# A change to a kernel

A Trainium2 kernel in raw Bass. Each change is traced through the code before it is run; then its result is given, and at the end why.

## The inputs

From the reference program:

~~~python
kernel_name = 'mk_seq_postln_d2_jaxref_r8_8f329f'
~~~

The reference program's inputs, by name, type and shape:

~~~text
L0_attn_x: float32 [2, 1024, 256]
L0_attn_w_qkv: float32 [256, 768]
L0_attn_w_out: float32 [256, 256]
L0_attn_ln_scale: float32 [16]
L0_attn_ln_bias: float32 [16]
L0_ffn_gate_w: float32 [2, 256]
L0_ffn_w_gate: float32 [2, 1024, 256]
L0_ffn_w_up: float32 [2, 1024, 256]
L0_ffn_w_down: float32 [2, 256, 1024]
L1_attn_Wq: float32 [256, 256]
L1_attn_bq: float32 [256]
L1_attn_Wk: float32 [256, 256]
L1_attn_bk: float32 [256]
L1_attn_Wv: float32 [256, 256]
L1_attn_bv: float32 [256]
L1_attn_Wo: float32 [256, 256]
L1_attn_bo: float32 [256]
L1_ffn_gate_w: float32 [256, 32]
L1_ffn_wg: float32 [32, 256, 96]
L1_ffn_wu: float32 [32, 256, 96]
L1_ffn_wd: float32 [32, 96, 256]
L1_ffn_sg: float32 [256, 192]
L1_ffn_su: float32 [256, 192]
L1_ffn_sd: float32 [192, 256]
~~~

## The kernel

This version passes the check below. Parts that the changes do not touch are left out, as marked.

~~~python
from contextlib import ExitStack
import numpy as np
import concourse.bass as bass
from concourse import mybir
F32 = mybir.dt.float32
F32R = mybir.dt.float32r
BF16 = mybir.dt.bfloat16
ALU = mybir.AluOpType
ACT = mybir.ActivationFunctionType
X_AXIS = mybir.AxisListType.X
XY_AXES = mybir.AxisListType.XY
P = 128
BATCH, SEQ, CH = 2, 1024, 256
TILES = SEQ // P
ALL_TILES = BATCH * TILES
KB = CH // P
BANK = 512
QCH = 512
EPS = 1e-5
WEIGHTS_AHEAD = 2
MASKED = -1e30
class Engine:
    def __init__(self, sem, one_by_one=False):
        self.sem, self.count, self.queue = sem, 0, []
        self.one_by_one = one_by_one
    def __call__(self, issue, *waits):
        if self.one_by_one and self.count:
            waits += ((self.sem, self.count),)
        self.count += 1
        self.queue.append((issue, tuple(flat(waits)), True))
        return (self.sem, self.count)
    def quiet(self, issue, *waits):
        self.queue.append((issue, tuple(flat(waits)), False))
    def play(self, eng):
        reached = {}
        for issue, waits, signals in self.queue:
            for sem, value in waits:
                if reached.get(sem, 0) < value:
                    eng.wait_ge(sem, value)
                    reached[sem] = value
            inst = issue(eng)
            if signals:
                inst.then_inc(self.sem, 1)
def flat(waits):
    for w in waits:
        if w is None:
            continue
        if isinstance(w, list):
            yield from flat(w)
        else:
            yield w
class Ring:
    def __init__(self, n):
        self.readers, self.at = [None] * n, 0
    def take(self):
        slot = self.at
        self.at = (self.at + 1) % len(self.readers)
        return slot, self.readers[slot]
    def give(self, slot, *tokens):
        self.readers[slot] = list(tokens)
def copy_on_pool(eng, out, in_):
    return eng.tensor_scalar(out, in_, 1.0, 0.0, ALU.mult, ALU.add)
class AttentionShape:
    def __init__(self, heads, softmax):
        self.heads, self.softmax = heads, softmax
        self.d = CH // heads
        self.rows = 32 if softmax else 64
        self.heads_per_group = P // self.rows
        self.groups = heads // self.heads_per_group
        self.quads = heads // 4
        self.groups_per_quad = 4 // self.heads_per_group
        self.v_row = heads * (self.d + 1) + 32
def build_program(nc, ins, out):
    ctx = ExitStack()
    with ctx:
        def sb(name, shape, dt=F32, stack=ctx):
            return stack.enter_context(nc.sbuf_tensor(name, shape, dt))
        def sem(name):
            return ctx.enter_context(nc.semaphore(name))
        pe, act, dve = (Engine(sem(f"{n}_done")) for n in ("pe", "act", "dve"))
        pool = Engine(sem("pool_done"), one_by_one=True)
        sync = Engine(None)
        def load(name, dst, src, *waits):
            s = sem(f"loaded_{name}")
            sync.quiet(lambda e: e.dma_start(dst, src).then_inc(s, 16), *waits)
            return (s, 16)
        def fence():
            return [(e.sem, e.count) for e in (pe, act, dve, pool)]
        psum = ctx.enter_context(nc.psum_tensor("psum", [P, 8 * BANK], F32))
# ... lines 90 to 93 left out
        ident = sb("ident", [P, P])
# ... lines 95 to 103 left out
        ident_in = load("ident", ident[:], ins["ident"])
# ... lines 105 to 108 left out
        mask_ready = [dve(lambda e: e.tensor_copy(ident_bf[:], ident[:]), ident_in),
                      dve(lambda e: e.tensor_copy(later_bf[:], later[:]), later_in)]
        def split(src, hi, lo, src_ready, free=None):
            t = pool(lambda e: copy_on_pool(e, hi, src), src_ready, free)
            return pool(lambda e: e.tensor_tensor(lo, src, hi.bitcast(F32), ALU.subtract), t)
        def products(dst, lhs, rhs, last=True, first=True):
            terms = []
            for (lh, ll), (rh, rl) in zip(lhs, rhs):
                terms += [(lh, rh), (lh, rl), (ll, rh)]
            return [(lambda e, a=a, b=b, s=first and i == 0, z=last and i == len(terms) - 1:
                     e.matmul(dst, a, b, start=s, stop=z)) for i, (a, b) in enumerate(terms)]
        def to_channels(src, hi, lo, src_ready, free):
            slot, slot_free = pairs.take()
            bank = psum[:, slot * 1024:(slot + 1) * 1024].rearrange("p (k n) -> p k n", k=KB)
            for k in range(KB):
                for i in range(4):
                    t = (lambda e, k=k, i=i, tile=src(i): e.transpose(
                        bank[:, k, i * P:(i + 1) * P], tile[:, k * P:(k + 1) * P], ident[:]))
                    if (k, i) == (KB - 1, 3):
                        turned = pe(t)
                    else:
                        pe.quiet(t, src_ready, slot_free, ident_in)
            hi_done = act(lambda e: e.activation(hi, bank, ACT.Copy), turned, free)
            lo_done = dve(lambda e: e.tensor_tensor(lo, bank, hi.bitcast(F32), ALU.subtract),
                          hi_done, free)
            pairs.give(slot, lo_done)
            return [hi_done, lo_done]
        def layernorm(c, ready):
            t0, t1 = 4 * c, 4 * c + 4
            stats = [dve(lambda e, t=t: e.bn_stats(ln_stats[:, t, :], x[:, t, :]), ready)
                     for t in range(t0, t1)]
            for t in range(t0, t1):
                moments = dve(lambda e, t=t: e.bn_aggr(ln_mean_var[:, t, :], ln_stats[:, t, :]), stats[-1])
            sd = dve(lambda e: e.tensor_scalar(ln_sd[:, t0:t1], ln_mean_var[:, t0:t1, 1], EPS, None,
                                               ALU.add), moments)
            sd = act(lambda e: e.activation(ln_sd[:, t0:t1], ln_sd[:, t0:t1], ACT.Sqrt), sd)
            rstd = dve(lambda e: e.reciprocal(ln_rstd[:, t0:t1], ln_sd[:, t0:t1]), sd)
            done = [dve(lambda e, t=t: e.tensor_scalar(x[:, t, :], x[:, t, :], ln_mean_var[:, t, 0:1],
                                                       ln_rstd[:, t:t + 1], ALU.subtract, ALU.mult), rstd)
                    for t in range(t0, t1)]
            return done[-1]
        stage_free = [None]
        def attention(layer, shape, start):
            s = ExitStack()
            H, d, R = shape.heads, shape.d, shape.rows
            HG = shape.heads_per_group
            def buf(name, sh, dt=F32):
                return sb(f"{name}{layer}", sh, dt, s)
            w_hi = buf("wqkv_hi", [P, KB, 3 * CH], F32R)
            w_lo = buf("wqkv_lo", [P, KB, 3 * CH], F32R)
            wo_hi = buf("wo_hi", [P, KB, CH], F32R)
            wo_lo = buf("wo_lo", [P, KB, CH], F32R)
            cos = buf("cos", [P, TILES, 2, d])
            sin = buf("sin", [P, TILES, 2, d])
            qk = buf("qk", [P, TILES, 2, CH])
            v = buf("v", [P, TILES, shape.v_row])
            xt = buf("xt", [P, 2 * KB * SEQ], F32R)
            xt_hi = xt[:, 0:KB * SEQ].rearrange("p (k n) -> p k n", k=KB)
            xt_lo = xt[:, KB * SEQ:].rearrange("p (k n) -> p k n", k=KB)
            q_rows = buf("q_rows", [P, 2, TILES * P], F32R)
            k_rows = buf("k_rows", [P, 1, TILES * P], F32R)
            qt = buf("qt", [P, 4, SEQ], F32R)
            kt = buf("kt", [P, SEQ])
            km = buf("km", [P, 2, 4, SEQ], F32R)
            probs = buf("probs", [P, WEIGHTS_AHEAD + 2, 4, QCH])
            o_cols = buf("o_cols", [P, 2, SEQ])
            ao = buf("ao", [P, TILES, CH])
            o_rcp = buf("o_rcp", [P, 2, TILES, 4])
            def masked_k(slot):
                return km[:, slot] if slot < 2 else xt[:, :].rearrange("p (h n) -> p h n", h=4)
            def pieces(rows, slot):
                return rows[:, slot, :].rearrange("p (t h f) -> p t h f", t=TILES, h=HG)
            w_in = load(f"wqkv{layer}", stage[:, 0:KB * 3 * CH].rearrange("p (k n) -> p k n", k=KB),
                        ins[f"wqkv{layer}"].rearrange("(k p) n -> p k n", p=P), stage_free[0])
            wo_in = load(f"wo{layer}", stage[:, KB * 3 * CH:KB * 4 * CH].rearrange("p (k n) -> p k n", k=KB),
# ... lines 184 to 188 left out
            wo_ready = split(stage[:, KB * 3 * CH:KB * 4 * CH], wo_hi[:, :, :].rearrange("p k n -> p (k n)"),
                             wo_lo[:, :, :].rearrange("p k n -> p (k n)"), wo_in, start)
            stage_free[0] = wo_ready
            v_ones = pool(lambda e: e.memset(v[:], 1.0), start)
            rows_clear = [dve(lambda e: e.memset(q_rows[:].bitcast(F32), 0.0), start),
                          dve(lambda e: e.memset(k_rows[:].bitcast(F32), 0.0), start),
                          dve(lambda e: e.memset(km[:].bitcast(F32), 0.0), start)]
            if shape.softmax:
                rows_clear.append(dve(lambda e: e.memset(
                    pieces(k_rows, 0)[:, :, :, 3 * d:3 * d + 2].bitcast(F32), 1.0), rows_clear[1]))
                neg_max = buf("neg_max", [P, 2, TILES, 4])
                flat_ao = ao[0:2].rearrange("p t n -> p (t n)")
                bias, bias_low = flat_ao[:, 0:4 * CH], flat_ao[:, 4 * CH:8 * CH]
# ... lines 202 to 209 left out
                b = dve(lambda e: e.tensor_tensor(bias_low, bias, bias_rows[:].bitcast(F32), ALU.subtract), b)
                b = dve(lambda e: e.tensor_scalar(bias_low, bias_low, pick[:, 1:2], None, ALU.mult), b)
                b = dve(lambda e: e.scalar_tensor_tensor(bias_rows[:], bias_rows[:].bitcast(F32), pick[:, 0:1],
                                                         bias_low, ALU.mult, ALU.add), b)
                o = dve(lambda e: e.memset(ones_f[:], 1.0), start)
                bias_ready = [b, dve(lambda e: e.tensor_copy(ones[:], ones_f[:]), o)]
            else:
                qk_scale = buf("qk_scale", [P, d])
                qk_bias = buf("qk_bias", [P, d])
                scale_in = load("qk_scale", qk_scale[:], ins["ln_scale"].partition_broadcast(P), start)
                shift_in = load("qk_bias", qk_bias[:], ins["ln_bias"].partition_broadcast(P), start)
                mom = buf("mom", [P, 3, 4, 2 * H])
                bias_ready = None
            q_taken = Ring(2)
            k_read, kt_read = [None], [None]
            qt_taken = Ring(4) if not shape.softmax else (Ring(2), Ring(2))
            km_taken = Ring(3 if shape.softmax else 2)
            p_taken = Ring(WEIGHTS_AHEAD + 2)
            oc_taken = Ring(2)
            for b in range(BATCH):
                before = fence() if b else start
                seq_x = x_ready[2 * b:2 * b + 2]
                xt_done = [to_channels(lambda i, c=c: x[:, b * TILES + 4 * c + i, :],
                                       xt_hi[:, :, c * 512:(c + 1) * 512], xt_lo[:, :, c * 512:(c + 1) * 512],
                                       seq_x[c], before) for c in range(2)]
                v_done, qk_done = [], [None] * TILES
                chain = {}
                def project(t):
                    slot, slot_free = pairs.take()
                    base = slot * 1024
                    cols = slice(t * P, (t + 1) * P)
                    first = True
                    for k in range(KB):
                        for a, w in ((xt_hi, w_hi), (xt_hi, w_lo), (xt_lo, w_hi)):
                            end = k == KB - 1 and a is xt_lo and not shape.softmax
                            pe.quiet(lambda e, a=a, w=w, k=k, f=first, z=end: e.matmul(
                                psum[:, base:base + 512], a[:, k, cols], w[:, k, 0:512], start=f, stop=z),
                                xt_done[t // 4], slot_free, w_ready)
                            mm = (lambda e, a=a, w=w, k=k, f=first, z=end: e.matmul(
                                psum[:, base + 512:base + 768], a[:, k, cols], w[:, k, 512:768], start=f, stop=z))
                            first = False
                            if end:
                                projected = pe(mm)
                            else:
                                pe.quiet(mm)
                    if shape.softmax:
                        pe.quiet(lambda e: e.matmul(psum[:, base:base + 512], ones[:], bias_rows[:, 0:512],
                                                    start=False, stop=True), bias_ready)
                        projected = pe(lambda e: e.matmul(psum[:, base + 512:base + 768], ones[:],
                                                          bias_rows[:, 512:768], start=False, stop=True))
                    vv = v[:, t, 0:H * (d + 1)].rearrange("p (h e) -> p h e", h=H)[:, :, 0:d]
                    v_out = act(lambda e: e.activation(
                        vv, psum[:, base + 512:base + 768].rearrange("p (h e) -> p h e", h=H), ACT.Copy),
                        projected, v_ones, before)
                    v_done.append(v_out)
                    u = t % 3
                    pq = psum[:, base:base + 512].rearrange("p (s h e) -> p s h e", s=2, h=H)
                    ra = probs[:, u, 0, :].rearrange("p (s h e) -> p s h e", s=2, h=H)
                    rb = probs[:, u, 1, :].rearrange("p (s h e) -> p s h e", s=2, h=H)
                    h2 = d // 2
                    def table(tb, lo, hi):
                        return tb[:, t, :, lo:hi].unsqueeze(2).to_broadcast([P, 2, H, hi - lo])
                    free = [before, chain.get(("free", u))]
                    a1 = dve(lambda e: e.tensor_tensor(ra, pq, table(cos, 0, d), ALU.mult),
                             projected, cos_in, free)
                    dve(lambda e: e.tensor_tensor(rb[:, :, :, 0:h2], pq[:, :, :, h2:d], table(sin, 0, h2),
                                                  ALU.mult), sin_in)
                    b2 = dve(lambda e: e.tensor_tensor(rb[:, :, :, h2:d], pq[:, :, :, 0:h2],
                                                       table(sin, h2, d), ALU.mult))
                    pairs.give(slot, v_out, b2)
                    if shape.softmax:
                        done = dve(lambda e: e.tensor_tensor(qk[:, t].rearrange("p s (h e) -> p s h e", h=H),
                                                             ra, rb, ALU.add), b2)
                        qk_done[t] = done
                        chain["free", u] = done
                        return
                    ra2 = probs[:, u, 0, :].rearrange("p (g e) -> p g e", e=d)
                    rb2 = probs[:, u, 1, :].rearrange("p (g e) -> p g e", e=d)
                    m = mom[:, u]
                    r = dve(lambda e: e.tensor_tensor(probs[:, u, 0, :], probs[:, u, 0, :], probs[:, u, 1, :],
                                                      ALU.add), b2)
                    r = dve(lambda e: e.tensor_reduce(m[:, 0], ra2, X_AXIS, ALU.add), r)
                    r = dve(lambda e: e.tensor_scalar(m[:, 0], m[:, 0], 1.0 / d, None, ALU.mult), r)
                    r = dve(lambda e: e.tensor_tensor(ra2, ra2, m[:, 0].unsqueeze(2).to_broadcast([P, 2 * H, d]),
                                                      ALU.subtract), r)
                    chain["sq", t] = act(lambda e: e.activation(rb2, ra2, ACT.Square), r)
                def spread(t):
                    u = t % 3
                    m = mom[:, u]
                    rb2 = probs[:, u, 1, :].rearrange("p (g e) -> p g e", e=d)
                    r = dve(lambda e: e.tensor_reduce(m[:, 1], rb2, X_AXIS, ALU.add), chain["sq", t])
                    r = dve(lambda e: e.tensor_scalar(m[:, 1], m[:, 1], 1.0 / d, EPS, ALU.mult, ALU.add), r)
                    chain["sd", t] = act(lambda e: e.activation(m[:, 2], m[:, 1], ACT.Sqrt), r)
                def scale(t):
                    u = t % 3
                    m = mom[:, u]
                    ra2 = probs[:, u, 0, :].rearrange("p (g e) -> p g e", e=d)
                    r = dve(lambda e: e.reciprocal(m[:, 3], m[:, 2]), chain["sd", t])
                    r = pool(lambda e: e.tensor_tensor(ra2, ra2, m[:, 3].unsqueeze(2).to_broadcast([P, 2 * H, d]),
                                                       ALU.mult), r)
                    r = pool(lambda e: e.tensor_tensor(ra2, ra2, qk_scale[:].unsqueeze(1).to_broadcast([P, 2 * H, d]),
                                                       ALU.mult), r, scale_in)
                    done = pool(lambda e: e.tensor_tensor(
                        qk[:, t].rearrange("p s (h e) -> p (s h) e", h=H), ra2,
                        qk_bias[:].unsqueeze(1).to_broadcast([P, 2 * H, d]), ALU.add), r, shift_in, before)
                    qk_done[t] = done
                    chain["free", u] = done
                for t in range(TILES + 2):
                    if t < TILES:
                        project(t)
                    if not shape.softmax:
                        if 1 <= t <= TILES:
                            spread(t - 1)
                        if 2 <= t:
                            scale(t - 2)
                projected_all = (pe.sem, pe.count)
                if shape.softmax:
                    rows_clear.append(dve(lambda e: e.memset(xt[:].bitcast(F32), 0.0), projected_all))
                    km_taken.give(2, rows_clear[-1])
                group_ready, qt_ready, km_ready = {}, {}, {}
                def cut_pieces(g):
                    slot, free = q_taken.take()
                    hd = slice(g * HG * d, (g + 1) * HG * d)
                    def src(which):
                        return qk[:, :, which, hd].rearrange("p t (h e) -> p t h e", h=HG)
                    def put(rows, at):
                        return pieces(rows, slot if rows is q_rows else 0)[:, :, :, at * d:(at + 1) * d]
                    hi_at = ((0, 1), (0, 2))
                    lo_at = ((2,), (1,)) if shape.softmax else ((2, 3), (1, 3))
                    waits = [qk_done, rows_clear, free, k_read[0]]
                    done = []
                    for which, rows in ((0, q_rows), (1, k_rows)):
                        h = pool(lambda e, w=which, r=rows: copy_on_pool(
                            e, put(r, hi_at[w][0]), src(w)), waits)
                        pool(lambda e, w=which, r=rows: copy_on_pool(e, put(r, hi_at[w][1]), src(w)))
                        low = pool(lambda e, w=which, r=rows: e.tensor_tensor(
                            put(r, lo_at[w][0]), src(w), put(r, hi_at[w][0]).bitcast(F32), ALU.subtract), h)
                        if not shape.softmax:
                            low = pool(lambda e, w=which, r=rows: copy_on_pool(
                                e, put(r, 3), put(r, lo_at[w][0]).bitcast(F32)), low)
                        elif which == 0:
                            low = pool(lambda e: e.memset(
                                pieces(q_rows, slot)[:, :, :, 3 * d:3 * d + 2].bitcast(F32), 0.0))
                        done.append(low)
                    group_ready[g] = [slot, done]
                def turn_pieces(g):
                    slot, done = group_ready[g]
                    def turn(rows, at, ready):
                        pair, pair_free = pairs.take()
                        for t in range(TILES):
                            tr = (lambda e, t=t: e.transpose(
                                psum[:, pair * 1024 + t * P:pair * 1024 + (t + 1) * P],
                                rows[:, at, t * P:(t + 1) * P].bitcast(F32), ident[:]))
                            if t == TILES - 1:
                                turned = pe(tr)
                            else:
                                pe.quiet(tr, ready, pair_free)
                        return pair, turned
                    ring = qt_taken[0] if shape.softmax else qt_taken
                    q_slot, q_free = ring.take()
                    pair, turned = turn(q_rows, slot, done[0])
                    q_out = act(lambda e, pair=pair: e.activation(
                        qt[:, q_slot, :], psum[:, pair * 1024:(pair + 1) * 1024], ACT.Copy), turned, q_free, before)
                    pairs.give(pair, q_out)
                    qt_ready[g] = (q_slot, q_out)
                    pair, turned = turn(k_rows, 0, done[1])
                    k_read[0] = turned
                    if not shape.softmax:
                        q_taken.give(slot, turned)
                    k_out = act(lambda e: e.activation(kt[:], psum[:, pair * 1024:(pair + 1) * 1024],
                                                       ACT.Copy), turned, kt_read[0], before)
                    pairs.give(pair, k_out)
                    quad, part = divmod(g, shape.groups_per_quad)
                    if part == 0:
                        m_slot, m_free = km_taken.take()
                        km_ready[quad] = [m_slot, m_free]
                    m_slot, m_free = km_ready[quad][0:2]
                    for h in range(HG):
                        r = slice(h * R, (h + 1) * R)
                        m_out = pool(lambda e, h=h, r=r: copy_on_pool(
                            e, masked_k(m_slot)[r, part * HG + h, :], kt[r, :]), k_out, m_free, rows_clear)
                    km_ready[quad].append(m_out)
                    kt_read[0] = m_out
                max_done = {}
                def max_units(g):
                    units = []
                    for i in range(TILES):
                        w = (i + 1) * P
                        per = 4 if w <= 256 else 2 if w <= 512 else 1
                        for h0 in range(0, 4, per):
                            units.append((i, w, h0, per))
                    return units
                def max_unit(g, unit):
                    i, w, h0, n = unit
                    slot, slot_free = pairs.take()
                    base = slot * 1024
                    q_slot, q_ready = qt_ready[g]
                    keys = masked_k(km_ready[g][0])
                    waits = [slot_free, q_ready, km_ready[g][2:], mask_ready]
                    q_cols = qt[:, q_slot, i * P:(i + 1) * P]
                    if w <= 256:
                        per, part, stride = 512 // w, w, w
                    elif w <= 512:
                        per, part, stride = 1, w, 512
                    else:
                        per, part, stride = 1, w // 2, 512
                    halves = w // part
                    for h in range(h0, h0 + n, per):
                        for c0 in range(0, w, part):
                            at = base + ((h - h0) * halves + c0 // part) * stride
                            last = c0 + part == w
                            pe.quiet(lambda e, h=h, at=at, c0=c0, z=not last: e.matmul(
                                psum[:, at:at + per * part].rearrange("p (h n) -> p h n", h=per), q_cols,
                                keys[:, h:h + per, c0:c0 + part], start=True, stop=z), waits)
                            if last:
                                dst = psum[:, at:at + per * part].rearrange(
                                    "p (h n) -> p h n", h=per)[:, :, part - P:part]
                                mm = (lambda e, dst=dst: e.matmul(
                                    dst, ident_bf[:], later_bf[:, 0, :].unsqueeze(1).to_broadcast([P, per, P]),
                                    start=False, stop=True))
                                if h == h0 + n - per:
                                    scored = pe(mm)
                                else:
                                    pe.quiet(mm)
                    view = psum[:, base:base + n * halves * stride].rearrange(
                        "p (h s n) -> p h s n", h=n, s=halves)[:, :, :, 0:part]
                    m = dve(lambda e: e.tensor_reduce(neg_max[:, g % 2, i, h0:h0 + n], view, XY_AXES, ALU.max,
                                                      negate=True), scored, max_done.get(("read", g - 2)), before)
                    pairs.give(slot, m)
                    max_done[g, i] = m
                    if i == TILES - 1 and h0 == 3:
                        qt_taken[0].give(q_slot, scored)
                def cut_max(g, half):
                    slot = group_ready[g][0]
                    t0, t1 = half * 4, half * 4 + 4
                    nm = neg_max[:, g % 2, t0:t1, :].unsqueeze(3)
                    at = pieces(q_rows, slot)[:, t0:t1, :, 3 * d:3 * d + 1]
                    at_lo = pieces(q_rows, slot)[:, t0:t1, :, 3 * d + 1:3 * d + 2]
                    m = pool(lambda e: copy_on_pool(e, at, nm), max_done[g, t1 - 1])
                    m = pool(lambda e: e.tensor_tensor(at_lo, nm, at.bitcast(F32), ALU.subtract), m)
                    if half:
                        max_done["read", g] = m
                    max_done["cut", g, half] = m
                def turn_max(g, half):
                    slot, m = group_ready[g][0], max_done["cut", g, half]
                    t0, t1 = half * 4, half * 4 + 4
                    pair, pair_free = pairs.take()
                    for t in range(t0, t1):
                        tr = (lambda e, t=t: e.transpose(
                            psum[:, pair * 1024 + (t - t0) * P:pair * 1024 + (t - t0 + 1) * P],
                            q_rows[:, slot, t * P:(t + 1) * P].bitcast(F32), ident[:]))
                        if t == t1 - 1:
                            turned = pe(tr)
                        else:
                            pe.quiet(tr, m, pair_free)
                    if half:
                        q_taken.give(slot, turned)
                    if half == 0:
                        q_slot, q_free = qt_taken[1].take()
                        qt_ready["max", g] = [q_slot, q_free]
                    q_slot, q_free = qt_ready["max", g][0:2]
                    q_out = act(lambda e: e.activation(qt[:, 2 + q_slot, half * 512:(half + 1) * 512],
                                                       psum[:, pair * 1024:pair * 1024 + 512], ACT.Copy),
                                turned, q_free, before)
                    pairs.give(pair, q_out)
                    qt_ready["max", g].append(q_out)
# ... lines 476 to 555 left out
                def normalize(quad):
# ... lines 557 to 560 left out
                    for t in range(TILES):
# ... lines 562 to 566 left out
                        else:
                            pe.quiet(tr, o_turn[quad][2:], pair_free)
                    oc_taken.give(oc, turned)
                    o = psum[:, pair * 1024:(pair + 1) * 1024].rearrange("p (t h e) -> p t h e", t=TILES, h=4)
                    r = dve(lambda e: e.reciprocal(o_rcp[:, quad % 2].unsqueeze(3), o[:, :, :, d:d + 1]), turned,
                            before)
                    dst = ao[:, :, quad * 4 * d:(quad + 1) * 4 * d].rearrange("p t (h e) -> p t h e", h=4)
                    done = dve(lambda e: e.tensor_tensor(
                        dst, o[:, :, :, 0:d], o_rcp[:, quad % 2].unsqueeze(3).to_broadcast([P, TILES, 4, d]),
                        ALU.mult), r)
                    pairs.give(pair, done)
                    return done
                first = (0, 1)
                for g in first:
                    cut_pieces(g)
                    turn_pieces(g)
                if shape.softmax:
                    for unit in max_units(0):
                        max_unit(0, unit)
                    cut_max(0, 0)
                    turn_max(0, 0)
                for quad in range(shape.quads):
                    steps = [(c, key) for c in range(SEQ // QCH) for key in range(4 * c + 4)]
                    between = []
                    if quad:
                        between.append((3, lambda q=quad - 1: normalize(q)))
                    if shape.softmax:
                        between.append((0, lambda q=quad: cut_max(q, 1)))
                        between.append((2, lambda q=quad: turn_max(q, 1)))
                        if quad + 2 < shape.quads:
                            between.append((4, lambda q=quad + 2: cut_pieces(q)))
                            between.append((9, lambda q=quad + 2: turn_pieces(q)))
                        if quad + 1 < shape.quads:
                            units = max_units(quad + 1)
                            for n, unit in enumerate(units):
                                between.append((0.5 + n * 11.5 / len(units),
                                                lambda q=quad + 1, unit=unit: max_unit(q, unit)))
                            between.append((7, lambda q=quad + 1: cut_max(q, 0)))
                            between.append((10, lambda q=quad + 1: turn_max(q, 0)))
                    elif quad + 1 < shape.quads:
                        between.append((0, lambda q=quad: cut_pieces(2 * q + 2)))
                        between.append((4, lambda q=quad: turn_pieces(2 * q + 2)))
                        between.append((5, lambda q=quad: cut_pieces(2 * q + 3)))
                        between.append((9, lambda q=quad: turn_pieces(2 * q + 3)))
                    between.sort(key=lambda p: p[0])
                    for n, (c, key) in enumerate(steps):
                        while between and between[0][0] <= n:
                            between.pop(0)[1]()
                        weights_step(quad, c, key)
                    for _, what in between:
                        what()
                ao_done = normalize(shape.quads - 1)
                for c in range(2):
                    cols = slice(c * 512, (c + 1) * 512)
                    turned = to_channels(lambda i, c=c: ao[:, 4 * c + i, :], xt_hi[:, :, cols], xt_lo[:, :, cols],
                                         ao_done, (pe.sem, pe.count))
# ... lines 623 to 644 left out
        def experts(layer, start, groups, n_experts):
            s = ExitStack()
            def buf(name, sh, dt=F32):
                return sb(f"{name}{layer}", sh, dt, s)
            T = BATCH * SEQ
# ... lines 650 to 660 left out
            E = n_experts
# ... lines 662 to 665 left out
            def weight_work(n):
# ... lines 667 to 669 left out
                def bring():
# ... lines 671 to 680 left out
                    for dst, src in srcs.values():
                        w_loads[1] += 16
                        sync.quiet(lambda e, dst=dst, src=src: e.dma_start(dst, src).then_inc(w_loads[0], 16),
                                   stage_free[0])
                    box["in"] = (w_loads[0], w_loads[1])
                work = [bring]
                for i, name in enumerate(("gate", "up", "down")):
                    rows = width if name == "down" else P
                    n_cols = tiles * CH if name == "down" else KB * cols
                    def cut(which, i=i, name=name, rows=rows, n_cols=n_cols):
                        src = stage[0:rows, i * 1024:i * 1024 + n_cols]
                        hi, lo = (p[0:rows, box["slot"], 0:n_cols] for p in parts[name])
                        if which == 0:
                            box["t"] = pool(lambda e: copy_on_pool(e, hi, src), box["in"], box["free"], start)
                        else:
                            box["t"] = pool(lambda e: e.tensor_tensor(lo, src, hi.bitcast(F32), ALU.subtract),
                                            box["t"])
                            if name == "down":
                                stage_free[0] = box["t"]
                                w_state[n] = (box["slot"], box["t"])
# ... lines 701 to 743 left out
            else:
                TOP_K = 6
# ... lines 746 to 752 left out
                F = groups[-1][0]
# ... lines 754 to 805 left out
            OUT = 6 * BANK
# ... lines 807 to 857 left out
                        def weights(name, k):
                            at = k * width * tiles + j * width
                            return tuple(p[:, w_slot, at:at + width] for p in parts[name])
# ... lines 861 to 897 left out
        attention(0, AttentionShape(16, softmax=False), None)
        experts(0, fence(), [(512 * n, P, 4, ("scaled", n // 2)) for n in range(4)], 2)
        attention(1, AttentionShape(32, softmax=True), fence())
# ... lines 901 to 907 left out
        def _(eng):
            sync.play(eng)
            eng.wait_ge(stored, 16 * (ALL_TILES // 4))
# ... lines 911 to 913 left out
        block.gpsimd(pool.play)
def rope_tables(base_freqs, angles, scale):
    c = np.cos(angles.astype(np.float64))
    s = np.sin(angles.astype(np.float64))
    cos = np.concatenate([c, c], -1)
    sin = np.concatenate([-s, s], -1)
    both = [np.stack([t * scale, t], 1).astype(np.float32) for t in (cos, sin)]
    return [np.ascontiguousarray(t.reshape(TILES, P, 2, -1).transpose(1, 0, 2, 3)) for t in both]
# ... lines 922 to 939 left out
def kernel(**inputs):
# ... lines 941 to 944 left out
    def by_channel(w):
        return w.transpose(1, 0, 2).reshape(CH, -1)
# ... lines 947 to 965 left out
    for name, value in arrays.items():
        value = np.ascontiguousarray(value)
        feeds[f"in_{name}"] = value
        ins[name] = nc.dram_tensor(f"in_{name}", value.shape, mybir.dt.from_np(value.dtype),
                                   kind="ExternalInput").ap()
    out = nc.dram_tensor("out", (BATCH, SEQ, CH), F32, kind="ExternalOutput").ap()
# ... lines 972 to 975 left out
~~~

## The check

Each version is built for the chip and then run in the instruction-level simulator with its race detector on. The run must end, and the outputs must be finite and agree with the reference within bounds. A version can fail by a data race, a semaphore race, a deadlock, NaN or inf, wrong values, a read of memory that it has not written, or a refusal by the build. The simulator fills memory that was never written with NaN and refuses most reads of bytes that still belong to an earlier tile.

## Change 1, to the kernel above

~~~diff
--- before.py
+++ after.py
@@ -147,6 +147,10 @@
                                                        ln_rstd[:, t:t + 1], ALU.subtract, ALU.mult), rstd)
                     for t in range(t0, t1)]
             return done[-1]
+        def zero(dst, *waits):
+            n = dst.shape[-1]
+            return act(lambda e: e.activation(dst, ident[:, 0:1].to_broadcast([P, n]), ACT.Copy, scale=0.0),
+                       ident_in, *waits)
         stage_free = [None]
         def attention(layer, shape, start):
             s = ExitStack()
@@ -174,6 +178,9 @@
             o_cols = buf("o_cols", [P, 2, SEQ])
             ao = buf("ao", [P, TILES, CH])
             o_rcp = buf("o_rcp", [P, 2, TILES, 4])
+            ROTATING = 6
+            def rotated(u, which):
+                return probs[:, u // 2, 2 * (u % 2) + which, :]
             def masked_k(slot):
                 return km[:, slot] if slot < 2 else xt[:, :].rearrange("p (h n) -> p h n", h=4)
             def pieces(rows, slot):
@@ -192,7 +199,7 @@
             v_ones = pool(lambda e: e.memset(v[:], 1.0), start)
             rows_clear = [dve(lambda e: e.memset(q_rows[:].bitcast(F32), 0.0), start),
                           dve(lambda e: e.memset(k_rows[:].bitcast(F32), 0.0), start),
-                          dve(lambda e: e.memset(km[:].bitcast(F32), 0.0), start)]
+                          [zero(km[:, i, h, :], start) for i in range(2) for h in range(4)]]
             if shape.softmax:
                 rows_clear.append(dve(lambda e: e.memset(
                     pieces(k_rows, 0)[:, :, :, 3 * d:3 * d + 2].bitcast(F32), 1.0), rows_clear[1]))
@@ -218,10 +225,10 @@
                 qk_bias = buf("qk_bias", [P, d])
                 scale_in = load("qk_scale", qk_scale[:], ins["ln_scale"].partition_broadcast(P), start)
                 shift_in = load("qk_bias", qk_bias[:], ins["ln_bias"].partition_broadcast(P), start)
-                mom = buf("mom", [P, 3, 4, 2 * H])
+                mom = buf("mom", [P, ROTATING, 4, 2 * H])
                 bias_ready = None
             q_taken = Ring(2)
-            k_read, kt_read = [None], [None]
+            k_read, kt_read = [None, None], [None, None]
             qt_taken = Ring(4) if not shape.softmax else (Ring(2), Ring(2))
             km_taken = Ring(3 if shape.softmax else 2)
             p_taken = Ring(WEIGHTS_AHEAD + 2)
@@ -262,10 +269,10 @@
                         vv, psum[:, base + 512:base + 768].rearrange("p (h e) -> p h e", h=H), ACT.Copy),
                         projected, v_ones, before)
                     v_done.append(v_out)
-                    u = t % 3
+                    u = t % ROTATING
                     pq = psum[:, base:base + 512].rearrange("p (s h e) -> p s h e", s=2, h=H)
-                    ra = probs[:, u, 0, :].rearrange("p (s h e) -> p s h e", s=2, h=H)
-                    rb = probs[:, u, 1, :].rearrange("p (s h e) -> p s h e", s=2, h=H)
+                    ra = rotated(u, 0).rearrange("p (s h e) -> p s h e", s=2, h=H)
+                    rb = rotated(u, 1).rearrange("p (s h e) -> p s h e", s=2, h=H)
                     h2 = d // 2
                     def table(tb, lo, hi):
                         return tb[:, t, :, lo:hi].unsqueeze(2).to_broadcast([P, 2, H, hi - lo])
@@ -283,27 +290,26 @@
                         qk_done[t] = done
                         chain["free", u] = done
                         return
-                    ra2 = probs[:, u, 0, :].rearrange("p (g e) -> p g e", e=d)
-                    rb2 = probs[:, u, 1, :].rearrange("p (g e) -> p g e", e=d)
+                    ra2 = rotated(u, 0).rearrange("p (g e) -> p g e", e=d)
+                    rb2 = rotated(u, 1).rearrange("p (g e) -> p g e", e=d)
                     m = mom[:, u]
-                    r = dve(lambda e: e.tensor_tensor(probs[:, u, 0, :], probs[:, u, 0, :], probs[:, u, 1, :],
-                                                      ALU.add), b2)
+                    r = dve(lambda e: e.tensor_tensor(rotated(u, 0), rotated(u, 0), rotated(u, 1), ALU.add), b2)
                     r = dve(lambda e: e.tensor_reduce(m[:, 0], ra2, X_AXIS, ALU.add), r)
                     r = dve(lambda e: e.tensor_scalar(m[:, 0], m[:, 0], 1.0 / d, None, ALU.mult), r)
                     r = dve(lambda e: e.tensor_tensor(ra2, ra2, m[:, 0].unsqueeze(2).to_broadcast([P, 2 * H, d]),
                                                       ALU.subtract), r)
                     chain["sq", t] = act(lambda e: e.activation(rb2, ra2, ACT.Square), r)
                 def spread(t):
-                    u = t % 3
+                    u = t % ROTATING
                     m = mom[:, u]
-                    rb2 = probs[:, u, 1, :].rearrange("p (g e) -> p g e", e=d)
+                    rb2 = rotated(u, 1).rearrange("p (g e) -> p g e", e=d)
                     r = dve(lambda e: e.tensor_reduce(m[:, 1], rb2, X_AXIS, ALU.add), chain["sq", t])
                     r = dve(lambda e: e.tensor_scalar(m[:, 1], m[:, 1], 1.0 / d, EPS, ALU.mult, ALU.add), r)
                     chain["sd", t] = act(lambda e: e.activation(m[:, 2], m[:, 1], ACT.Sqrt), r)
                 def scale(t):
-                    u = t % 3
+                    u = t % ROTATING
                     m = mom[:, u]
-                    ra2 = probs[:, u, 0, :].rearrange("p (g e) -> p g e", e=d)
+                    ra2 = rotated(u, 0).rearrange("p (g e) -> p g e", e=d)
                     r = dve(lambda e: e.reciprocal(m[:, 3], m[:, 2]), chain["sd", t])
                     r = pool(lambda e: e.tensor_tensor(ra2, ra2, m[:, 3].unsqueeze(2).to_broadcast([P, 2 * H, d]),
                                                        ALU.mult), r)
@@ -314,82 +320,81 @@
                         qk_bias[:].unsqueeze(1).to_broadcast([P, 2 * H, d]), ALU.add), r, shift_in, before)
                     qk_done[t] = done
                     chain["free", u] = done
-                for t in range(TILES + 2):
-                    if t < TILES:
-                        project(t)
-                    if not shape.softmax:
-                        if 1 <= t <= TILES:
-                            spread(t - 1)
-                        if 2 <= t:
-                            scale(t - 2)
-                projected_all = (pe.sem, pe.count)
-                if shape.softmax:
-                    rows_clear.append(dve(lambda e: e.memset(xt[:].bitcast(F32), 0.0), projected_all))
-                    km_taken.give(2, rows_clear[-1])
                 group_ready, qt_ready, km_ready = {}, {}, {}
-                def cut_pieces(g):
-                    slot, free = q_taken.take()
+                def cut_pieces(g, t0=0, t1=TILES, hurry=False):
+                    if t0 == 0:
+                        group_ready[g] = [*q_taken.take(), None]
+                    slot, free = group_ready[g][0:2]
                     hd = slice(g * HG * d, (g + 1) * HG * d)
                     def src(which):
-                        return qk[:, :, which, hd].rearrange("p t (h e) -> p t h e", h=HG)
+                        return qk[:, t0:t1, which, hd].rearrange("p t (h e) -> p t h e", h=HG)
                     def put(rows, at):
-                        return pieces(rows, slot if rows is q_rows else 0)[:, :, :, at * d:(at + 1) * d]
+                        return pieces(rows, slot if rows is q_rows else 0)[:, t0:t1, :, at * d:(at + 1) * d]
+                    def copy(dst, src, *waits):
+                        if hurry:
+                            return act(lambda e: e.activation(dst, src, ACT.Copy), *waits)
+                        return pool(lambda e: copy_on_pool(e, dst, src), *waits)
                     hi_at = ((0, 1), (0, 2))
                     lo_at = ((2,), (1,)) if shape.softmax else ((2, 3), (1, 3))
-                    waits = [qk_done, rows_clear, free, k_read[0]]
+                    waits = [qk_done[t0:t1], rows_clear, free, k_read[t0 // 4:t1 // 4]]
                     done = []
                     for which, rows in ((0, q_rows), (1, k_rows)):
-                        h = pool(lambda e, w=which, r=rows: copy_on_pool(
-                            e, put(r, hi_at[w][0]), src(w)), waits)
-                        pool(lambda e, w=which, r=rows: copy_on_pool(e, put(r, hi_at[w][1]), src(w)))
-                        low = pool(lambda e, w=which, r=rows: e.tensor_tensor(
-                            put(r, lo_at[w][0]), src(w), put(r, hi_at[w][0]).bitcast(F32), ALU.subtract), h)
+                        hi = copy(put(rows, hi_at[which][0]), src(which), waits)
+                        low = (dve if hurry else pool)(lambda e, w=which, r=rows: e.tensor_tensor(
+                            put(r, lo_at[w][0]), src(w), put(r, hi_at[w][0]).bitcast(F32), ALU.subtract),
+                            hi, waits)
+                        hi = copy(put(rows, hi_at[which][1]), src(which), waits)
+                        last = [hi, low]
                         if not shape.softmax:
-                            low = pool(lambda e, w=which, r=rows: copy_on_pool(
-                                e, put(r, 3), put(r, lo_at[w][0]).bitcast(F32)), low)
+                            last.append(copy(put(rows, 3), put(rows, lo_at[which][0]).bitcast(F32), low))
                         elif which == 0:
-                            low = pool(lambda e: e.memset(
-                                pieces(q_rows, slot)[:, :, :, 3 * d:3 * d + 2].bitcast(F32), 0.0))
-                        done.append(low)
-                    group_ready[g] = [slot, done]
-                def turn_pieces(g):
-                    slot, done = group_ready[g]
+                            last.append((dve if hurry else pool)(lambda e: e.memset(
+                                pieces(q_rows, slot)[:, t0:t1, :, 3 * d:3 * d + 2].bitcast(F32), 0.0), waits))
+                        done.append(last)
+                    group_ready[g][2] = done
+                def turn_pieces(g, t0=0, t1=TILES):
+                    slot, _, done = group_ready[g]
+                    cols = slice(t0 * P, t1 * P)
                     def turn(rows, at, ready):
                         pair, pair_free = pairs.take()
-                        for t in range(TILES):
+                        for t in range(t0, t1):
                             tr = (lambda e, t=t: e.transpose(
-                                psum[:, pair * 1024 + t * P:pair * 1024 + (t + 1) * P],
+                                psum[:, pair * 1024 + (t - t0) * P:pair * 1024 + (t - t0 + 1) * P],
                                 rows[:, at, t * P:(t + 1) * P].bitcast(F32), ident[:]))
-                            if t == TILES - 1:
+                            if t == t1 - 1:
                                 turned = pe(tr)
                             else:
                                 pe.quiet(tr, ready, pair_free)
-                        return pair, turned
-                    ring = qt_taken[0] if shape.softmax else qt_taken
-                    q_slot, q_free = ring.take()
-                    pair, turned = turn(q_rows, slot, done[0])
-                    q_out = act(lambda e, pair=pair: e.activation(
-                        qt[:, q_slot, :], psum[:, pair * 1024:(pair + 1) * 1024], ACT.Copy), turned, q_free, before)
+                        return pair, psum[:, pair * 1024:pair * 1024 + (t1 - t0) * P], turned
+                    if t0 == 0:
+                        q_slot, q_free = (qt_taken[0] if shape.softmax else qt_taken).take()
+                        qt_ready[g] = (q_slot, [q_free])
+                    q_slot, q_ready = qt_ready[g]
+                    pair, at, turned = turn(q_rows, slot, done[0])
+                    q_out = act(lambda e, at=at: e.activation(qt[:, q_slot, cols], at, ACT.Copy),
+                                turned, q_ready[0], before)
                     pairs.give(pair, q_out)
-                    qt_ready[g] = (q_slot, q_out)
-                    pair, turned = turn(k_rows, 0, done[1])
-                    k_read[0] = turned
-                    if not shape.softmax:
+                    q_ready.append(q_out)
+                    pair, at, turned = turn(k_rows, 0, done[1])
+                    for half in range(t0 // 4, t1 // 4):
+                        k_read[half] = turned
+                    if not shape.softmax and t1 == TILES:
                         q_taken.give(slot, turned)
-                    k_out = act(lambda e: e.activation(kt[:], psum[:, pair * 1024:(pair + 1) * 1024],
-                                                       ACT.Copy), turned, kt_read[0], before)
+                    k_out = act(lambda e, at=at: e.activation(kt[:, cols], at, ACT.Copy),
+                                turned, kt_read[t0 // 4:t1 // 4], before)
                     pairs.give(pair, k_out)
                     quad, part = divmod(g, shape.groups_per_quad)
-                    if part == 0:
+                    if part == 0 and t0 == 0:
                         m_slot, m_free = km_taken.take()
                         km_ready[quad] = [m_slot, m_free]
                     m_slot, m_free = km_ready[quad][0:2]
                     for h in range(HG):
                         r = slice(h * R, (h + 1) * R)
                         m_out = pool(lambda e, h=h, r=r: copy_on_pool(
-                            e, masked_k(m_slot)[r, part * HG + h, :], kt[r, :]), k_out, m_free, rows_clear)
+                            e, masked_k(m_slot)[r, part * HG + h, cols], kt[r, cols]), k_out, m_free, rows_clear)
                     km_ready[quad].append(m_out)
-                    kt_read[0] = m_out
+                    for half in range(t0 // 4, t1 // 4):
+                        kt_read[half] = m_out
                 max_done = {}
                 def max_units(g):
                     units = []
@@ -576,15 +581,38 @@
                         ALU.mult), r)
                     pairs.give(pair, done)
                     return done
-                first = (0, 1)
-                for g in first:
-                    cut_pieces(g)
-                    turn_pieces(g)
+                HALF = TILES // 2
+                def first_max(i0, i1):
+                    for unit in max_units(0):
+                        if i0 <= unit[0] < i1:
+                            max_unit(0, unit)
+                for t in range(TILES + 2):
+                    if t < TILES:
+                        project(t)
+                    if not shape.softmax:
+                        if 1 <= t <= TILES:
+                            spread(t - 1)
+                        if 2 <= t:
+                            scale(t - 2)
+                    if shape.softmax and t == HALF + 1:
+                        cut_pieces(0, 0, HALF, hurry=True)
+                        turn_pieces(0, 0, HALF)
+                    if shape.softmax and HALF + 1 < t < TILES:
+                        first_max(2 * (t - HALF - 2), 2 * (t - HALF - 1))
+                projected_all = (pe.sem, pe.count)
                 if shape.softmax:
-                    for unit in max_units(0):
-                        max_unit(0, unit)
+                    cut_pieces(0, HALF, TILES, hurry=True)
+                    turn_pieces(0, HALF, TILES)
+                    km_taken.give(2, [zero(masked_k(2)[:, h, :], projected_all) for h in range(4)])
+                    cut_pieces(1)
+                    turn_pieces(1)
+                    first_max(HALF, TILES)
                     cut_max(0, 0)
                     turn_max(0, 0)
+                else:
+                    for g in (0, 1):
+                        cut_pieces(g, hurry=True)
+                        turn_pieces(g)
                 for quad in range(shape.quads):
                     steps = [(c, key) for c in range(SEQ // QCH) for key in range(4 * c + 4)]
                     between = []
@@ -605,9 +633,9 @@
                             between.append((10, lambda q=quad + 1: turn_max(q, 0)))
                     elif quad + 1 < shape.quads:
                         between.append((0, lambda q=quad: cut_pieces(2 * q + 2)))
-                        between.append((4, lambda q=quad: turn_pieces(2 * q + 2)))
-                        between.append((5, lambda q=quad: cut_pieces(2 * q + 3)))
-                        between.append((9, lambda q=quad: turn_pieces(2 * q + 3)))
+                        between.append((3, lambda q=quad: turn_pieces(2 * q + 2)))
+                        between.append((3, lambda q=quad: cut_pieces(2 * q + 3)))
+                        between.append((7, lambda q=quad: turn_pieces(2 * q + 3)))
                     between.sort(key=lambda p: p[0])
                     for n, (c, key) in enumerate(steps):
                         while between and between[0][0] <= n:
~~~

### Trace

1. The diff, hunk by hunk.
 - `zero(dst, *waits)`: an ACT Copy with scale 0.0 from `ident`.
 - `rotated`: places 6 scratch pairs in `probs`.
 - `rows_clear`: `km` slots 0 and 1 are cleared by 8 ACT calls instead of one DVE memset.
 - `mom` goes from 3 to 6 sets. `k_read` and `kt_read` become two-entry lists.
 - `project`, `spread`, `scale`: `t % 6` and `rotated`.
 - `cut_pieces` and `turn_pieces`: ranges `t0..t1`, a `hurry` path on ACT and DVE, `group_ready[g]` of three entries, `qt_ready[g]` holding a list.
 - Main order: for softmax, the first half of group 0 is cut, turned and scored inside the projection loop. The clearing of `xt` moves after `turn_pieces(0, HALF, TILES)`.
 - The `between` keys for the non-softmax layer become 0, 3, 3, 7.

2. `zero`. `dst` is `km[:, i, h, :]`, [128, 1024]. The input is `ident[:, 0:1]` broadcast to 1024. It waits for `ident_in`, and 0 times a finite value is 0. The Trainium skill gives ACTIVATE as `func(scale * in + bias)`, and ACT may read and write SBUF. Pool copies into `km` wait for `rows_clear`, and `flat` opens the nested list. `rows_clear[1]` is still the `k_rows` memset. This closes.

3. `rotated`. u = 0 gives slot 0 entries 0 and 1; u = 3 gives slot 1 entries 2 and 3; u = 5 gives slot 2 entries 2 and 3. `probs` has 4 slots of 4 entries, so no pair overlaps another. At t = 6, u = 0 waits for `chain["free", 0]`, set by tile 0. For the non-softmax layer, `scale(0)` is called at t = 2, before that lookup. Closed by `free = [before, chain.get(("free", u))]`.

4. Space. `mom` grows by 3·4·32·4 = 1536 bytes in layer 0. The common buffers of both attentions add to 164096 bytes per partition. Layer 0 adds 2048 (cos, sin), 9728 (v), 128 and 3072, giving 179072. Layer 1 adds 1024, 10240 and 256, giving 175616; with `bias_rows` (4096), `ones` and `ones_f` (512 each, if layer buffers) it is 180736. Those three declarations are not printed, so the comparison is not certain, but on that layout layer 0 stays below the layer that already fits.

5. `hurry` cut, group 0, batch 0. ACT writes the high part after `waits`. DVE writes `low` after `hi`. ACT writes the second copy. For the non-softmax layer, a third ACT copy waits for `low`. All tokens but the first copy's, which `low` waits for, reach `done`, and the transposes wait for `done[0]` or `done[1]`. The DVE memset of columns 3d:3d+2 precedes the transposes through `last`, and `cut_max` writes there only after `max_done`. Does the half form read a `qk` tile that is not ready? `qk_done[0:4]` is filled at t = 5. This closes too.

6. Half turn and first scores. `turn_pieces(0, 0, 4)` fills `qt[..., 0:512]`, `kt[:, 0:512]` and `masked_k(m_slot)[r, h, 0:512]`. At t = 6 `first_max(0, 2)` runs, at t = 7 `first_max(2, 4)`; the widest read is w = 512. `q_ready` then holds the first `q_out`, and `km_ready[0][2:]` the first `m_out`. In batch 0 the slot is 0, cleared by `rows_clear`, and nothing reads beyond column 512. Batch 0 closes.

7. Which `km` slot does batch 1 get? `km_taken = Ring(3 if shape.softmax else 2)` is made before `for b in range(BATCH)`. Layer 1 has heads 32, `rows` 32, `heads_per_group` 4, groups 8, quads 8, `groups_per_quad` 1. Each batch therefore takes 8 slots, batch 0 these: 0, 1, 2, 0, 1, 2, 0, 1. `self.at` is then 2. No printed line resets it; `give` does not move it. Batch 1 group 0 takes slot 2, and `masked_k(2)` is `xt[:, :].rearrange("p (h n) -> p h n", h=4)`.

8. Before the change, the `xt` memset and `km_taken.give(2, rows_clear[-1])` preceded every `turn_pieces`, so starting a batch at slot 2 worked. Now, in batch 1 at t = 5, `turn_pieces(0, 0, HALF)` calls `km_taken.take()`, gets slot 2 with batch 0's old readers, and Pool copies `kt[r, 0:512]` into `xt` at block h, columns 0..511. Does that hit `project(6)` or `project(7)`? Those read columns 768..895 and 896..1023 of each 1024 block; the written columns belong to tiles 0..3, whose projections are behind `qk_done[0:4]`. There is no overlap with the running projections here.

9. However, `xt` is not zero there. `first_max` in batch 1 reads `keys[:, h, 0:w]` over 128 partitions. Only partitions 32h..32h+31 of block h hold keys, the others still hold the transposed input. The row maxima are wrong. They are shifts inside the softmax, so this alone need not spoil the output.

10. After the loop: `projected_all = (pe.sem, pe.count)`, then `cut_pieces(0, 4, 8)` and `turn_pieces(0, 4, 8)`. The latter queues on ACT `k_out` into `kt[:, 512:1024]`, and on Pool four copies into `masked_k(2)[r, h, 512:1024]`, each waiting for `k_out, m_free, rows_clear`. `m_free` is the value taken in step 8 and knows nothing of the coming clear.

11. Next comes `km_taken.give(2, [zero(masked_k(2)[:, h, :], projected_all) for h in range(4)])`. Each ACT call writes all 128 partitions and columns 0..1023 of block h. Its waits are `ident_in` and `projected_all`, a PE count from before the second half was turned. It follows `k_out` on ACT, but nothing makes it wait for the Pool `m_out`. Pool waits for `k_out` only. So Pool writes `xt[32h:32h+32, h*1024+512 : (h+1)*1024]` while ACT writes the same bytes, and no semaphore orders them. The skill says engines run in parallel and synchronize only through semaphores. This is a write-write race.

12. Is the first half ordered with the clear? `projected_all` counts the scores of t = 6 and 7, which waited for the first `m_out`; so those keys are written, then erased. Quad 0 of batch 1 would also have zero keys for columns 0..511 when `weights_step` reads slot 2 (its own lines are left out). The values would be wrong as well.

13. Later readers: `first_max(HALF, TILES)` waits for `km_ready[0][2:]`, Pool tokens only, and reads blocks that ACT is clearing. `turn_pieces(1)` takes slot 0 in batch 1, and its ACT work follows the zeros in queue order, but the quad 0 keys have no token from the clear. A second unordered pair is possible there.

14. Remaining places. The `between` keys 3 and 3 keep list order under a stable sort, so the turn of 2q+2 precedes the cut of 2q+3 and `k_read` is set. Half indices 0:1, 1:2 and 0:2 of `k_read` and `kt_read` match the ranges. Tokens are made in program order, so no cycle appears.

15. Weighing. Batch 1 of the softmax layer starts at `km` slot 2, which is `xt`. The clear and the Pool key copies are unordered on the same bytes, on every schedule. The erased keys would give wrong values, but only at the output comparison; the race is met first. The forecast is a data race.

Verdict before the run: it fails with a data race (chance of passing: 4 in 100).

### Result

The version failed with a data race.

~~~text
RaceCondition: Single-core race (core 0)
WRITE(xt1) without proper synchronization with prior op WRITE(xt1) which is Activation instruction #704, but this WRITE is only synchronized with Activation instructions through #703.
Prior Instruction I-13409 : ACT Activation out=[dt.float32r@xt1_set:[[4096, 128], [1, 1024]]] in=[dt.float32@ident_set:[[128, 128], [0, 1024]], 0, 0, 0] func=ActivationFunctionType.Copy  update:S[act_done]++1
Current Instruction I-18400 :  PL TensorScalarPtr wait:S[pool_done]>=477 out=[dt.float32r@xt1_set+512:[[4096, 32], [1, 512]]] in=[dt.float32@kt1_set+512:[[1024, 32], [1, 512]], 1, 0] op0=AluOpType.mult reverse0=False op1=AluOpType.add reverse1=False apply_transpose=False is_tensor_scalar_addr=False is_scalar_tensor_tensor=False is_tensor_tensor_scan=False negate_second_output=False  update:S[pool_done]++1
~~~

## Trying a fix

Steps 7, 10 and 11 found it: I-13409 (ACT #704) is `zero` on block 0 of `xt1`; I-18400 is Pool's second-half key copy, synchronized through #703. The clear is sound only while slot 2 goes untaken, so each batch must start `km_taken` at slot 0.

~~~diff
--- before.py
+++ after.py
@@ -322,4 +322,5 @@
                     chain["free", u] = done
                 group_ready, qt_ready, km_ready = {}, {}, {}
+                km_taken.at = 0
                 def cut_pieces(g, t0=0, t1=TILES, hurry=False):
                     if t0 == 0:
~~~

Batch 1 now takes slots 0, 1, 2 like batch 0, so groups 0 and 1 stay in `km`, and group 2 takes `xt` with the clear's tokens as `m_free`. Reuse of slots 0 and 1 is ordered by their readers and by `before`, through `k_out`. Layer 0 takes four slots of two per batch, so nothing moves there. Left-out `weights_step` lines and values not yet compared are the remaining risk. Chance of passing: 88 in 100.

The patched version passed the check.

The passing run confirms that the race is gone and that the values agree; the patched version was not run on a chip. The patch cures the fault, adds no wait and keeps the whole change. The cause's "each batch must start `km_taken` at slot 0" is too strong: from slot 1, group 1 would take slot 2 after `give`. The forecast leaves the unprinted `weights_step` open, and says so.

## Why change 1 failed

A new writer of a buffer must be ordered after the earlier writes and reads of the same bytes; across engines that takes a wait, made directly or inherited through an earlier wait. Before the change, the clear and `give` preceded each batch's first `take`, so any starting slot worked. A chip would be harmed: engines synchronize only through semaphores, and the clear can erase keys. That rule is the Trainium skill's, on its page "Trainium Architecture — The Big Picture"; the slot arithmetic is the code's.

The trace in hindsight. The forecast was right. Steps 7, 10 and 11 decided it and hold: the slot at the start of batch 1, `m_free` taken before the clear, and ACT against Pool on the upper 512 columns of a block. The step 4 totals recount: 164096, 179072, 175616 and 180736 bytes; the last rests on unprinted declarations, as it says. Step 12's second fault, first-half keys written and then erased, goes with the same slot, and the patched version does not have it; its effect on the output was not run and leans on the left-out `weights_step`. The passing run leaves no doubt open about space or the `hurry` path in the simulator.

To carry over. When a block that clears or releases a ring slot is moved behind the first `take`, work out which slot each pass of the outer loop starts on, since a ring built outside the loop keeps its position. A taker that ran before `give` holds the old tokens.
